# A change to a kernel

A Trainium2 kernel in raw Bass. Each change is traced through the code before it is run; then its result is given, and at the end why.

## The inputs

The reference program's inputs, by name, type and shape:

~~~text
x: float32 [4, 512, 512]
itok_BxS_13_99985: int32 [4, 512]
ctx_2048: float32 [4, 512, 512]
g_xattn: float32 [1]
g_ffn: float32 [1]
L0_ffn_W_base: float32 [512, 512]
L0_ffn_b_base: float32 [512]
L0_ffn_A_s: float32 [512, 16]
L0_ffn_B_s: float32 [16, 512]
L0_ffn_A_r: float32 [6, 512, 16]
L0_ffn_B_r: float32 [6, 16, 512]
L0_ffn_W_router: float32 [512, 6]
L0_ffn_b_router: float32 [6]
~~~

## The kernel

This version passes the check below. Parts that the changes do not touch are left out, as marked.

~~~python
from contextlib import ExitStack
import concourse.bass as bass
from concourse import mybir
ALU = mybir.AluOpType
ACT = mybir.ActivationFunctionType
AX = mybir.AxisListType
F32 = mybir.dt.float32
F32R = mybir.dt.float32r
F16 = mybir.dt.float16
I32 = mybir.dt.int32
P = 128
VOCAB = 25000
EPS = 1e-5
TOP_K = 2
EXTRA_AT = 12
def build_block(nc, x, ids, ct, gates, w_ffn, w_up, b_router, out):
    N, D = x.shape
    S = ct.shape[0]
    KC = D // P
    TILES = N // P
    EXTRAS = S - 1
    ITEMS = TILES + EXTRAS
    TPP = N // P
    PER_EXPERT = VOCAB // S
    E = b_router.shape[0]
    LORA = w_up.shape[0] - 1
    R = LORA // (E + 1)
    WN = w_ffn.shape[1]
    NA = (WN // 2 + 1) // 2 * 2
    NB = WN - NA
    BB = D - NA
    HR = BB + LORA
    assert NA <= 512 and NB <= 512 and LORA + 1 <= P and ITEMS == 19 and TILES == 16
    def tile_position(t):
        return t if t < EXTRA_AT else t + EXTRAS
    with ExitStack() as ctx:
        def sb(name, shape, dt=F32):
            return ctx.enter_context(nc.sbuf_tensor(name, shape, dt))
        def bank(name):
            return ctx.enter_context(nc.psum_tensor(name, [P, 512], F32))
        def sem(name):
            return ctx.enter_context(nc.semaphore(name))
        xg = sb("xg", [P, ITEMS * D])
        ct_split = sb("ct_split", [P, S * KC * 2 * D], F32R)
        ct_stage = sb("ct_stage", [P, 2, KC, D])
        w_stage = sb("w_stage", [P, KC, WN])
        w_split = sb("w_split", [P, KC, 2, WN], F32R)
        up_stage = sb("up_stage", [P, D])
        up_split = sb("up_split", [P, 2, D], F32R)
        h = sb("h", [P, D])
        hT = sb("hT", [P, 2, D], F32R)
        silu = sb("silu", [P, D])
        act = sb("act", [P, D])
        actT = sb("actT", [P, 2, D], F32R)
# ... lines 55 to 63 left out
        before = sb("before", [P, P], F16)
        ones = sb("ones", [P, P], F16)
        first_row = sb("first_row", [P, P], F16)
        iota_row = sb("iota_row", [P, P], F16)
# ... lines 68 to 79 left out
        slot_lo = sb("slot_lo", [P, TPP], I32)
# ... lines 81 to 85 left out
        lo_onehot = sb("lo_onehot", [P, TPP, P], F16)
# ... lines 87 to 97 left out
        gates_t = sb("gates_t", [P, 2])
        br = sb("br", [P, E])
# ... lines 100 to 110 left out
        z_ps, hT_ps, actT_ps, y_ps = bank("z_ps"), bank("hT_ps"), bank("actT_ps"), bank("y_ps")
        ffn_a = [bank("ffn_a0"), bank("ffn_a1")]
        ffn_b = [bank("ffn_b0"), bank("ffn_b1")]
        hwT_ps = actT_ps
        sort_ps, perm_ps, lead_ps = ffn_a[0], ffn_a[1], ffn_b[0]
        ids_loaded, gates_loaded, br_loaded = sem("ids_loaded"), sem("gates_loaded"), sem("br_loaded")
        ct_loaded = [sem(f"ct_loaded{s}") for s in range(S)]
        w_loaded, up_loaded = sem("w_loaded"), sem("up_loaded")
# ... lines 119 to 121 left out
        consts_ready = sem("consts_ready")
        pool_step = sem("pool_step")
        dve_step = sem("dve_step")
        gates_ready = sem("gates_ready")
        totals_ready, bases_done = sem("totals_ready"), sem("bases_done")
        perm_in_ready, perm_done = sem("perm_in_ready"), sem("perm_done")
        rows_ready, keys_ready, lead_done, tables_ready = (
            sem("rows_ready"), sem("keys_ready"), sem("lead_done"), sem("tables_ready"))
        ct_hi_ready, ct_lo_ready = sem("ct_hi_ready"), sem("ct_lo_ready")
        w_hi_ready, w_lo_ready = sem("w_hi_ready"), sem("w_lo_ready")
        stats_ready, rstd_ready, h_ready = sem("stats_ready"), sem("rstd_ready"), sem("h_ready")
        hT_done, hT_hi_ready, hT_lo_ready = sem("hT_done"), sem("hT_hi_ready"), sem("hT_lo_ready")
        z_done, silu_ready, act_ready = sem("z_done"), sem("silu_ready"), sem("act_ready")
# ... lines 135 to 139 left out
        ffn_done, max_ready, exp_ready = sem("ffn_done"), sem("max_ready"), sem("exp_ready")
        hw_ready, hwT_done, hwT_hi_ready, hwT_lo_ready = (
            sem("hw_ready"), sem("hwT_done"), sem("hwT_hi_ready"), sem("hwT_lo_ready"))
        up_done, out_ready = sem("up_done"), sem("out_ready")
        bn_ready, bn2_ready = sem("bn_ready"), sem("bn2_ready")
        router_step = sem("router_step")
        block = ctx.enter_context(nc.Block())
        CONSTS = 12
        def cols(tensor, position, width=D):
            return tensor[:, bass.ds(position * width, width)]
        @block.sync
        def _(sp):
            sp.dma_start(ids_sb[:], ids.rearrange("(p c) -> p c", c=TPP)).then_inc(ids_loaded, 16)
            sp.dma_start(gates_raw[:], gates.partition_broadcast(P)).then_inc(gates_loaded, 16)
            for s in range(S):
                if s >= 2:
                    sp.wait_ge(ct_hi_ready, s - 1)
                    sp.wait_ge(ct_lo_ready, s - 1)
                sp.dma_start(ct_stage[:, s % 2],
                             ct[s].rearrange("(k p) n -> p k n", p=P)).then_inc(ct_loaded[s], 16)
            sp.dma_start(w_stage[:], w_ffn.rearrange("(k p) n -> p k n", p=P)).then_inc(w_loaded, 16)
            sp.wait_ge(consts_ready, CONSTS)
            sp.dma_start(up_stage[0:LORA + 1, :], w_up).then_inc(up_loaded, 16)
            sp.dma_start(br[:], b_router.partition_broadcast(P)).then_inc(br_loaded, 16)
            for q in range(ITEMS):
                sp.wait_ge(x_landed[q], 16)
                sp.sem_inc(x_ready, 1)
            sp.wait_ge(out_stored, 16 * TILES)
        @block.gpsimd
        def _(pool):
            nc.gpsimd.memset(before[:], 1.0).then_inc(pool_step, 1)
            nc.gpsimd.memset(scan_keep[:], 1.0).then_inc(pool_step, 1)
            nc.gpsimd.iota(iota_row[:], [[1, P]], base=0, channel_multiplier=0,
                           allow_small_or_imprecise_dtypes=True).then_inc(consts_ready, 1)
            nc.gpsimd.iota(no_key[:, 0, :], [[1, TPP]], base=0, channel_multiplier=TPP,
                           allow_small_or_imprecise_dtypes=True).then_inc(consts_ready, 1)
            nc.gpsimd.iota(tile_starts[:], [[P, TILES - 1]], base=P, channel_multiplier=0,
                           allow_small_or_imprecise_dtypes=True).then_inc(consts_ready, 1)
# ... lines 178 to 187 left out
            nc.gpsimd.affine_select(out=before[:], in_=before[:], compare_op=ALU.is_gt, fill=0.0,
                                    base=0, pattern=[[1, P]], channel_multiplier=-1
                                    ).then_inc(consts_ready, 1)
            keep = scan_keep[:].rearrange("p (s c) -> p s c", c=TPP)
            nc.gpsimd.affine_select(out=keep, in_=keep, compare_op=ALU.is_gt, fill=0.0, base=0,
                                    pattern=[[0, S], [1, TPP]], channel_multiplier=0
                                    ).then_inc(consts_ready, 1)
            pool.wait_ge(pool_step, 4)
            nc.gpsimd.affine_select(out=ident[:], in_=ident[:], compare_op=ALU.not_equal, fill=1.0,
                                    base=0, pattern=[[-1, P]], channel_multiplier=1
                                    ).then_inc(consts_ready, 1)
            nc.gpsimd.affine_select(out=pair_least[:], in_=pair_least[:], compare_op=ALU.is_ge,
                                    fill=-1.5e-38, base=0, pattern=[[-1, E], [1, E]],
                                    channel_multiplier=0).then_inc(consts_ready, 1)
            nc.gpsimd.memset(up_stage[:], 0.0).then_inc(consts_ready, 1)
            nc.gpsimd.memset(minus_half[:], -0.5).then_inc(consts_ready, 1)
            pool.wait_ge(consts_ready, CONSTS)
            def root(n, done, step):
                nc.gpsimd.tensor_scalar(var_eps[:], stats[:, 1:2], EPS, 1.0, ALU.add, ALU.mult
                                        ).then_inc(pool_step, 1)
                pool.wait_ge(pool_step, step)
                nc.gpsimd.tensor_tensor(rstd[:], var_eps[:], minus_half[:], ALU.pow).then_inc(done, 1)
                pool.wait_ge(done, n + 1)
            AHEAD = 3
            pool.wait_ge(rows_ready, 1)
            for q in range(ITEMS + AHEAD):
                if q < ITEMS:
# ... lines 215 to 218 left out
                if n >= 0:
                    pool.wait_ge(stats_ready, n + 1)
                    root(n, rstd_ready, 4 + n + 1)
            LAG = 4
            for n in range(TILES + LAG):
                if n < TILES:
                    pool.wait_ge(stats2_ready, n + 1)
                    root(n, rstd2_ready, 4 + ITEMS + n + 1)
                t = n - LAG
                if t >= 0:
                    q = tile_position(t)
                    pool.wait_ge(out_ready, t + 1)
                    nc.gpsimd.indirect_dma_start(
                        out, bass.IndirectOffsetOnAxis(row_index[:, q:q + 1], 0), cols(xg, q), None
                    ).then_inc(out_stored, 16)
        @block.scalar
        def _(act_e):
            act_e.wait_ge(gates_loaded, 16)
            nc.scalar.activation(gates_t[:], gates_raw[:], ACT.Tanh).then_inc(gates_ready, 1)
            for s in range(S):
                act_e.wait_ge(ct_loaded[s], 16)
                dst = cols(ct_split, s, KC * 2 * D).rearrange("p (k h n) -> p k h n", k=KC, h=2)
                nc.scalar.activation(dst[:, :, 0, :], ct_stage[:, s % 2], ACT.Copy
                                     ).then_inc(ct_hi_ready, 1)
            act_e.wait_ge(w_loaded, 16)
            nc.scalar.activation(w_split[:, :, 0, :], w_stage[:], ACT.Copy).then_inc(w_hi_ready, 1)
            act_e.wait_ge(up_loaded, 16)
            nc.scalar.activation(up_split[:, 0], up_stage[:], ACT.Copy).then_inc(w_hi_ready, 1)
            def hT_hi(q):
                act_e.wait_ge(hT_done, q + 1)
                nc.scalar.activation(hT[:, 0], hT_ps[:], ACT.Copy).then_inc(hT_hi_ready, 1)
            def item(q, last=False):
                act_e.wait_ge(z_done, q + 1)
                nc.scalar.activation(silu[:], z_ps[:], ACT.Silu).then_inc(silu_ready, 1)
                if not last:
                    hT_hi(q + 1)
                act_e.wait_ge(actT_done, q + 1)
                nc.scalar.activation(actT[:, 0], actT_ps[:], ACT.Copy).then_inc(actT_hi_ready, 1)
            def h2T_hi(l, parity):
                act_e.wait_ge(h2T_done, l + 1)
                nc.scalar.activation(h2T[:, parity, 0], hT_ps[:], ACT.Copy).then_inc(h2T_hi_ready, 1)
            def expo(l):
                act_e.wait_ge(max_ready, l + 1)
                nc.scalar.activation(expd[:], logits[:], ACT.Exp, bias=neg_max[:],
                                     accum_out=exp_sum[:]).then_inc(exp_ready, 1)
            def hwT_hi(l):
                act_e.wait_ge(hwT_done, l + 1)
                nc.scalar.activation(hwT[:, 0], hwT_ps[:, 0:P], ACT.Copy).then_inc(hwT_hi_ready, 1)
            hT_hi(0)
            with act_e.Fori(0, ITEMS - 1) as q:
                item(q)
            q = ITEMS - 1
            act_e.wait_ge(z_done, q + 1)
            nc.scalar.activation(silu[:], z_ps[:], ACT.Silu).then_inc(silu_ready, 1)
            h2T_hi(0, 0)
            act_e.wait_ge(actT_done, q + 1)
            nc.scalar.activation(actT[:, 0], actT_ps[:], ACT.Copy).then_inc(actT_hi_ready, 1)
            h2T_hi(1, 1)
            def tile(l, parity):
                expo(l - 1)
                h2T_hi(l + 1, 1 - parity)
                hwT_hi(l - 1)
            with act_e.Fori(1, TILES - 2, 2) as l:
                tile(l, 1)
                tile(l + 1, 0)
            for l in (TILES - 1, TILES):
                expo(l - 1)
                hwT_hi(l - 1)
        @block.tensor
        def _(pe):
            pe.wait_ge(consts_ready, CONSTS)
            pe.wait_ge(totals_ready, 1)
            nc.tensor.matmul(sort_ps[:, 0:S], before[:], totals[:], start=True, stop=False)
            nc.tensor.matmul(sort_ps[:, 0:S], ones[:], totals_before[:], start=False, stop=True)
            nc.tensor.matmul(sort_ps[:, S:2 * S], ones[:], totals_before[:], start=True, stop=True
                             ).then_inc(bases_done, 1)
            pe.wait_ge(perm_in_ready, 1)
            for c in range(TPP):
                last = nc.tensor.matmul(perm_ps[:, 0:2 * ITEMS], lo_onehot[:, c, :],
                                        item_vals[:, c].rearrange("p a b -> p (a b)"),
                                        start=(c == 0), stop=(c == TPP - 1))
            last.then_inc(perm_done, 1)
            pe.wait_ge(keys_ready, 1)
            nc.tensor.matmul(lead_ps[:, 0:ITEMS], first_row[:], row_key[:], start=True, stop=True
                             ).then_inc(lead_done, 1)
            def split_product(ps, lhs, rhs, k, first, last, lhs_chunk=True):
                at = slice(k * P, (k + 1) * P)
                nc.tensor.matmul(ps, lhs[:, 0, at], rhs(0), start=first, stop=False)
                nc.tensor.matmul(ps, lhs[:, 0, at], rhs(1), start=False, stop=False)
                return nc.tensor.matmul(ps, lhs[:, 1, at], rhs(0), start=False, stop=last)
            def transpose_chunks(ps, src):
                for k in range(KC):
                    at = slice(k * P, (k + 1) * P)
                    last = nc.tensor.transpose(ps[:, at], src[:, at], ident[:])
                return last
            def expert_product(ps, lhs, key):
                for k in range(KC):
                    last = split_product(
                        ps[:], lhs,
                        lambda part: ct_split[:, bass.ds(((key * KC + k) * 2 + part) * D, D)],
                        k, k == 0, k == KC - 1)
                return last
            def key_of(q):
                return pe.value_load(key_table[0:1, bass.ds(q, 1)], min_val=0, max_val=S - 1)
            def transpose_h(q):
                pe.wait_ge(h_ready, q + 1)
                transpose_chunks(hT_ps, h).then_inc(hT_done, 1)
            def product_z(q):
                pe.wait_ge(hT_hi_ready, q + 1)
                pe.wait_ge(hT_lo_ready, q + 1)
                expert_product(z_ps, hT, key_of(q)).then_inc(z_done, 1)
            def product_y(q):
                pe.wait_ge(actT_hi_ready, q + 1)
                pe.wait_ge(actT_lo_ready, q + 1)
                expert_product(y_ps, actT, key_of(q)).then_inc(y_done, 1)
            def transpose_act(q):
                pe.wait_ge(act_ready, q + 1)
                transpose_chunks(actT_ps, act).then_inc(actT_done, 1)
            def transpose_h2(l):
                pe.wait_ge(h2_ready, l + 1)
                transpose_chunks(hT_ps, h).then_inc(h2T_done, 1)
            def ffn_chunks(l, parity, ks):
                lhs = h2T[:, parity]
                for k in ks:
                    split_product(ffn_a[parity][:, 0:NA], lhs,
                                  lambda part: w_split[:, k, part, 0:NA], k, k == 0, k == KC - 1)
                    last = split_product(ffn_b[parity][:, 0:NB], lhs,
                                         lambda part: w_split[:, k, part, NA:WN], k, k == 0, k == KC - 1)
                return last
            def ffn_begin(l, parity):
                pe.wait_ge(h2T_hi_ready, l + 1)
                pe.wait_ge(h2T_lo_ready, l + 1)
                ffn_chunks(l, parity, (0, 1))
            def transpose_hw(l):
                pe.wait_ge(hw_ready, l + 1)
                nc.tensor.transpose(hwT_ps[:, 0:P], hw[:], ident[:]).then_inc(hwT_done, 1)
            def product_up(l, parity):
                pe.wait_ge(hwT_hi_ready, l + 1)
                pe.wait_ge(hwT_lo_ready, l + 1)
                for ps, lo_col, hi_col in ((ffn_a[parity], 0, NA), (ffn_b[parity], NA, D)):
                    for left, right in ((0, 0), (0, 1), (1, 0)):
                        last = nc.tensor.matmul(ps[:, 0:hi_col - lo_col], hwT[:, left],
                                                up_split[:, right, lo_col:hi_col],
                                                start=False, stop=(left == 1), skip_group_check=True)
                last.then_inc(up_done, 1)
            transpose_h(0)
            pe.wait_ge(ct_hi_ready, S)
            pe.wait_ge(ct_lo_ready, S)
            pe.wait_ge(tables_ready, 1)
            product_z(0)
            transpose_h(1)
            transpose_act(0)
            product_z(1)
            transpose_h(2)
            product_y(0)
            transpose_act(1)
            with pe.Fori(2, ITEMS - 1) as q:
                product_z(q)
                transpose_h(q + 1)
                pe.wait_ge(x2_ready, q - 1)
                product_y(q - 1)
                transpose_act(q)
            product_z(ITEMS - 1)
            transpose_h2(0)
            pe.wait_ge(x2_ready, ITEMS - 2)
            product_y(ITEMS - 2)
            transpose_act(ITEMS - 1)
            pe.wait_ge(w_hi_ready, 2)
            pe.wait_ge(w_lo_ready, 2)
            ffn_begin(0, 0)
            transpose_h2(1)
            ffn_chunks(0, 0, (2, 3)).then_inc(ffn_done, 1)
            pe.wait_ge(x2_ready, ITEMS - 1)
            product_y(ITEMS - 1)
            def tile(l, parity, bank_used=True, ahead=True):
                if bank_used:
                    pe.wait_ge(out_ready, l - 1)
                ffn_begin(l, parity)
                if ahead:
                    transpose_h2(l + 1)
                ffn_chunks(l, parity, (2,))
                transpose_hw(l - 1)
                ffn_chunks(l, parity, (3,)).then_inc(ffn_done, 1)
                product_up(l - 1, 1 - parity)
            tile(1, 1, bank_used=False)
            with pe.Fori(2, TILES - 3, 2) as l:
                tile(l, 0)
# ... lines 406 to 411 left out
        def _(dve):
            steps = [0]
            def after(ins):
                steps[0] += 1
                ins.then_inc(dve_step, 1)
                dve.wait_ge(dve_step, steps[0])
# ... lines 418 to 425 left out
            after(nc.vector.memset(hw[:], 0.0))
            nc.vector.memset(hw[:, LORA:LORA + 1], 1.0)
            after(nc.vector.memset(first_row[0:1, :], 1.0))
            dve.wait_ge(ids_loaded, 16)
            for s in range(1, S):
                last = ts(at_least[:, s, :], ids_sb[:], float(PER_EXPERT * (S - s)), None, ALU.is_lt)
            after(last)
            after(tt(onehot[:], at_least[:, 0:S, :], at_least[:, 1:S + 1, :], ALU.subtract))
            dve.wait_ge(consts_ready, CONSTS)
            after(nc.vector.tensor_tensor_scan(
                rank[:].rearrange("p s c -> p (s c)"), scan_keep[:],
                onehot[:].rearrange("p s c -> p (s c)"), 0.0, ALU.mult, ALU.add))
            cp(totals[:], rank[:, :, TPP - 1])
            nc.vector.tensor_tensor_scan(
                totals_before[:, 1:S], scan_ones[:, 1:S], rank[:, 0:S - 1, TPP - 1], 0.0,
                ALU.mult, ALU.add).then_inc(totals_ready, 1)
            after(nc.vector.tensor_reduce(no_key[:, 1, :], at_least[:, 1:S, :].rearrange("p s c -> p c s"),
                                          axis=AX.X, op=ALU.add))
# ... lines 444 to 455 left out
            for a in range(2):
                tt(item_vals[:, :, a, :], in_item[:],
                   no_key[:, a, :].unsqueeze(2).to_broadcast([P, TPP, ITEMS]), ALU.mult)
            tt(lo_onehot[:], iota_row[:].unsqueeze(1).to_broadcast([P, TPP, P]),
               slot_lo[:].unsqueeze(2).to_broadcast([P, TPP, P]), ALU.is_equal).then_inc(perm_in_ready, 1)
            dve.wait_ge(perm_done, 1)
            cp(row_index[:], perm_ps[:, 0:ITEMS]).then_inc(rows_ready, 1)
            cp(row_key[:], perm_ps[:, ITEMS:2 * ITEMS]).then_inc(keys_ready, 1)
            after(ts(past_extras[:], item_tile[:], float(EXTRA_AT), float(EXTRAS), ALU.is_ge, ALU.mult))
            tt(target_table[:], item_tile[:], past_extras[:], ALU.add)
            dve.wait_ge(lead_done, 1)
            after(cp(item_key[:], lead_ps[:, 0:ITEMS]))
            extra = slice(EXTRA_AT, EXTRA_AT + EXTRAS)
            after(tt(starts_inside[:], item_key[:, extra], extra_key[:], ALU.not_equal))
            after(cp(item_key[:, extra], extra_key[:]))
            cp(key_table[:], item_key[:]).then_inc(tables_ready, 1)
            after(tt(gate_mask[:], row_key[:], item_key[:], ALU.is_equal))
            after(tt(gate_mask[:, extra], gate_mask[:, extra], starts_inside[:], ALU.mult))
            dve.wait_ge(gates_ready, 1)
            after(ts(gate_mask[:], gate_mask[:], gates_t[:, 0:1], None, ALU.mult))
            def item_stats(q):
                dve.wait_ge(x_ready, q + 1)
                nc.vector.bn_stats(bn[:], cols(xg, q)).then_inc(bn_ready, 1)
            def aggregate(done):
                nc.vector.bn_aggr(stats[:], bn[:]).then_inc(done, 1)
            def item_norm(q):
                dve.wait_ge(rstd_ready, q + 1)
                ts(h[:], cols(xg, q), stats[:, 0:1], rstd[:],
                   ALU.subtract, ALU.mult).then_inc(h_ready, 1)
            def hT_lo(q):
                dve.wait_ge(hT_hi_ready, q + 1)
                tt(hT[:, 1], hT_ps[:], hT[:, 0].bitcast(F32), ALU.subtract).then_inc(hT_lo_ready, 1)
            def activate(q, bn_sem=None, bn_count=0):
                if bn_sem is not None:
                    dve.wait_ge(bn_sem, bn_count)
                dve.wait_ge(silu_ready, q + 1)
                tt(act[:], z_ps[:], silu[:], ALU.mult).then_inc(act_ready, 1)
            def actT_lo(q):
                dve.wait_ge(actT_hi_ready, q + 1)
                tt(actT[:, 1], actT_ps[:], actT[:, 0].bitcast(F32), ALU.subtract).then_inc(actT_lo_ready, 1)
            def add_product(q, target):
                dve.wait_ge(y_done, q + 1)
                rows = cols(xg, target)
                nc.vector.scalar_tensor_tensor(rows, y_ps[:], gate_mask[:, bass.ds(q, 1)], rows,
                                               ALU.mult, ALU.add).then_inc(x2_ready, 1)
            def target_of(q):
                return dve.value_load(target_table[0:1, bass.ds(q, 1)], min_val=0, max_val=ITEMS - 1)
            def ct_lo(s):
                dve.wait_ge(ct_hi_ready, s + 1)
                dst = cols(ct_split, s, KC * 2 * D).rearrange("p (k h n) -> p k h n", k=KC, h=2)
                tt(dst[:, :, 1, :], ct_stage[:, s % 2], dst[:, :, 0, :].bitcast(F32), ALU.subtract
                   ).then_inc(ct_lo_ready, 1)
            ct_lo(0)
            ct_lo(1)
            item_stats(0)
            dve.wait_ge(bn_ready, 1)
            aggregate(stats_ready)
            ct_lo(2)
            item_norm(0)
            item_stats(1)
            dve.wait_ge(bn_ready, 2)
            aggregate(stats_ready)
            ct_lo(3)
            hT_lo(0)
            item_norm(1)
            dve.wait_ge(w_hi_ready, 2)
            tt(w_split[:, :, 1, :], w_stage[:], w_split[:, :, 0, :].bitcast(F32), ALU.subtract
               ).then_inc(w_lo_ready, 1)
            tt(up_split[:, 1], up_stage[:], up_split[:, 0].bitcast(F32), ALU.subtract
               ).then_inc(w_lo_ready, 1)
            def item(q, first=False):
                item_stats(q + 2)
                activate(q, bn_ready, q + 3)
                aggregate(stats_ready)
                hT_lo(q + 1)
                item_norm(q + 2)
                if not first:
                    add_product(q - 1, target_of(q - 1))
                actT_lo(q)
            item(0, first=True)
            with dve.Fori(1, EXTRA_AT + 1) as q:
                item(q)
            dve.wait_ge(x_ready, ITEMS)
            with dve.Fori(EXTRA_AT + 1, ITEMS - 2) as q:
                dve.wait_ge(x2_ready, q - 1)
                item(q)
            def tile_stats(p):
                nc.vector.bn_stats(bn[:], cols(xg, p)).then_inc(bn2_ready, 1)
            def tile_norm(l, p):
                dve.wait_ge(rstd2_ready, l + 1)
                ts(h[:], cols(xg, p), stats[:, 0:1], rstd[:],
                   ALU.subtract, ALU.mult).then_inc(h2_ready, 1)
            def h2T_lo(l, parity):
                dve.wait_ge(h2T_hi_ready, l + 1)
                tt(h2T[:, parity, 1], hT_ps[:], h2T[:, parity, 0].bitcast(F32), ALU.subtract
                   ).then_inc(h2T_lo_ready, 1)
            RSTEPS = 7
            def route(l, parity):
                ps = ffn_b[parity]
                n = [l * RSTEPS]
                def done(ins):
                    n[0] = n[0] + 1
                    ins.then_inc(router_step, 1)
                    dve.wait_ge(router_step, n[0])
                dve.wait_ge(ffn_done, l + 1)
                done(tt(logits[:], ps[:, HR:HR + E], br[:], ALU.add))
                nc.vector.tensor_reduce(neg_max[:], logits[:], axis=AX.X, op=ALU.max, negate=True
                                        ).then_inc(max_ready, 1)
                done(tt(pair_diff[:], logits[:].unsqueeze(1).to_broadcast([P, E, E]),
                        logits[:].unsqueeze(2).to_broadcast([P, E, E]), ALU.subtract))
                done(tt(beats[:], pair_diff[:], pair_least[:], ALU.is_gt))
                done(nc.vector.tensor_reduce(beaten_by[:], beats[:], axis=AX.X, op=ALU.add))
                dve.wait_ge(exp_ready, l + 1)
                nc.vector.reciprocal(exp_inv[:], exp_sum[:]).then_inc(router_step, 1)
                n[0] = n[0] + 1
                done(nc.vector.scalar_tensor_tensor(chosen[:], beaten_by[:], float(TOP_K), expd[:],
                                                    ALU.is_lt, ALU.mult))
                done(ts(weights[:, 1:], chosen[:], exp_inv[:], None, ALU.mult))
                tt(hw[:, 0:LORA].rearrange("p (e r) -> p e r", r=R),
                   ps[:, BB:BB + LORA].rearrange("p (e r) -> p e r", r=R),
                   weights[:].unsqueeze(2).to_broadcast([P, E + 1, R]), ALU.mult).then_inc(hw_ready, 1)
            def hwT_lo(l):
                dve.wait_ge(hwT_hi_ready, l + 1)
                tt(hwT[:, 1], hwT_ps[:, 0:P], hwT[:, 0].bitcast(F32), ALU.subtract
                   ).then_inc(hwT_lo_ready, 1)
            def finish(l, p, parity):
                dve.wait_ge(up_done, l + 1)
                for ps, lo_col, hi_col in ((ffn_a[parity], 0, NA), (ffn_b[parity], NA, D)):
                    rows = xg[:, bass.ds(p * D + lo_col, hi_col - lo_col)]
                    last = nc.vector.scalar_tensor_tensor(rows, ps[:, 0:hi_col - lo_col], gates_t[:, 1:2], rows,
                                                          ALU.mult, ALU.add)
                last.then_inc(out_ready, 1)
            q = ITEMS - 2
            dve.wait_ge(x2_ready, q - 1)
            tile_stats(0)
# ... lines 591 to 608 left out
            tile_norm(2, 2)
            dve.wait_ge(br_loaded, 16)
            add_product(q, q)
            def tile(l, parity, finish_at=None, ahead_at=None, lo=True):
                route(l - 1, 1 - parity)
                if ahead_at is not None:
                    tile_stats(ahead_at)
                    dve.wait_ge(bn2_ready, l + 3)
                if finish_at is not None:
                    finish(l - 2, finish_at, parity)
                if ahead_at is not None:
                    aggregate(stats2_ready)
                if lo:
                    h2T_lo(l + 1, 1 - parity)
                if ahead_at is not None:
                    tile_norm(l + 2, ahead_at)
                hwT_lo(l - 1)
            tile(1, 1, ahead_at=3)
            dve.wait_ge(x2_ready, ITEMS)
            with dve.Fori(2, EXTRA_AT - 3, 2) as l:
                tile(l, 0, l - 2, l + 2)
                tile(l + 1, 1, l - 1, l + 3)
            with dve.Fori(EXTRA_AT - 2, TILES - 3, 2) as l:
                tile(l, 0, l - 2, l + 2 + EXTRAS)
                tile(l + 1, 1, l - 1, l + 3 + EXTRAS)
            tile(TILES - 2, 0, tile_position(TILES - 4))
            tile(TILES - 1, 1, tile_position(TILES - 3), lo=False)
            tile(TILES, 0, tile_position(TILES - 2), lo=False)
            finish(TILES - 1, tile_position(TILES - 1), 1)
def kernel(x, itok_BxS_13_99985, ctx_2048, g_xattn, g_ffn, L0_ffn_W_base, L0_ffn_b_base, L0_ffn_A_s,
           L0_ffn_B_s, L0_ffn_A_r, L0_ffn_B_r, L0_ffn_W_router, L0_ffn_b_router):
    import concourse.bacc as bacc
    import numpy as np
    from concourse.bass_utils import run_bass_kernel_spmd
    D = x.shape[-1]
    arrays = {
        "x_rows": np.asarray(x).reshape(-1, D),
        "ids": np.asarray(itok_BxS_13_99985).reshape(-1),
        "ct": np.asarray(ctx_2048)[::-1].transpose(0, 2, 1),
        "gates": np.concatenate([np.asarray(g_xattn), np.asarray(g_ffn)]),
        "w_ffn": np.concatenate(
            [np.asarray(L0_ffn_W_base), np.asarray(L0_ffn_A_s),
             np.asarray(L0_ffn_A_r).transpose(1, 0, 2).reshape(D, -1), np.asarray(L0_ffn_W_router)], axis=1),
        "w_up": np.concatenate(
            [np.asarray(L0_ffn_B_s), np.asarray(L0_ffn_B_r).reshape(-1, D),
             np.asarray(L0_ffn_b_base)[None]], axis=0),
        "b_router": np.asarray(L0_ffn_b_router),
    }
    arrays = {name: np.ascontiguousarray(a) for name, a in arrays.items()}
    nc = bacc.Bacc("TRN2", target_bir_lowering=False, num_devices=1)
    args = [nc.dram_tensor(name, a.shape, mybir.dt.from_np(a.dtype), kind="ExternalInput").ap()
            for name, a in arrays.items()]
    out = nc.dram_tensor("out", arrays["x_rows"].shape, F32, kind="ExternalOutput").ap()
    build_block(nc, args[0], args[1], args[2], args[3], args[4], args[5], args[6], out)
    r = run_bass_kernel_spmd(nc, [arrays], core_ids=[0])
    return r.results[0]["out"].reshape(x.shape)
~~~

## The check

Each version is built for the chip and then run in the instruction-level simulator with its race detector on. The run must end, and the outputs must be finite and agree with the reference within bounds. A version can fail by a data race, a semaphore race, a deadlock, NaN or inf, wrong values, a read of memory that it has not written, or a refusal by the build. The simulator fills memory that was never written with NaN and refuses most reads of bytes that still belong to an earlier tile.

## Change 1, to the kernel above

~~~diff
--- before.py
+++ after.py
@@ -42,12 +42,13 @@
             return ctx.enter_context(nc.semaphore(name))
         xg = sb("xg", [P, ITEMS * D])
         ct_split = sb("ct_split", [P, S * KC * 2 * D], F32R)
-        ct_stage = sb("ct_stage", [P, 2, KC, D])
-        w_stage = sb("w_stage", [P, KC, WN])
-        w_split = sb("w_split", [P, KC, 2, WN], F32R)
-        up_stage = sb("up_stage", [P, D])
+        ct_stage = sb("ct_stage", [P, S, KC, D])
+        w_split = sb("w_split", [P, KC * 2 * WN], F32R)
         up_split = sb("up_split", [P, 2, D], F32R)
+        w_stage = ct_stage[:, 0:2].rearrange("p s k n -> p (s k n)")[:, 0:KC * WN]
+        up_stage = ct_stage[:, 2, 0, :]
         h = sb("h", [P, D])
+        scaled = sb("scaled", [P, D])
         hT = sb("hT", [P, 2, D], F32R)
         silu = sb("silu", [P, D])
         act = sb("act", [P, D])
@@ -123,6 +124,7 @@
         pool_step = sem("pool_step")
         dve_step = sem("dve_step")
         gates_ready = sem("gates_ready")
+        up_zeroed = sem("up_zeroed")
         totals_ready, bases_done = sem("totals_ready"), sem("bases_done")
         perm_in_ready, perm_done = sem("perm_in_ready"), sem("perm_done")
         rows_ready, keys_ready, lead_done, tables_ready = (
@@ -140,11 +142,11 @@
         ffn_done, max_ready, exp_ready = sem("ffn_done"), sem("max_ready"), sem("exp_ready")
         hw_ready, hwT_done, hwT_hi_ready, hwT_lo_ready = (
             sem("hw_ready"), sem("hwT_done"), sem("hwT_hi_ready"), sem("hwT_lo_ready"))
-        up_done, out_ready = sem("up_done"), sem("out_ready")
+        up_done, scaled_ready, out_ready = sem("up_done"), sem("scaled_ready"), sem("out_ready")
         bn_ready, bn2_ready = sem("bn_ready"), sem("bn2_ready")
         router_step = sem("router_step")
         block = ctx.enter_context(nc.Block())
-        CONSTS = 12
+        CONSTS = 11
         def cols(tensor, position, width=D):
             return tensor[:, bass.ds(position * width, width)]
         @block.sync
@@ -152,15 +154,13 @@
             sp.dma_start(ids_sb[:], ids.rearrange("(p c) -> p c", c=TPP)).then_inc(ids_loaded, 16)
             sp.dma_start(gates_raw[:], gates.partition_broadcast(P)).then_inc(gates_loaded, 16)
             for s in range(S):
-                if s >= 2:
-                    sp.wait_ge(ct_hi_ready, s - 1)
-                    sp.wait_ge(ct_lo_ready, s - 1)
-                sp.dma_start(ct_stage[:, s % 2],
-                             ct[s].rearrange("(k p) n -> p k n", p=P)).then_inc(ct_loaded[s], 16)
-            sp.dma_start(w_stage[:], w_ffn.rearrange("(k p) n -> p k n", p=P)).then_inc(w_loaded, 16)
-            sp.wait_ge(consts_ready, CONSTS)
+                sp.dma_start(ct_stage[:, s], ct[s].rearrange("(k p) n -> p k n", p=P)).then_inc(ct_loaded[s], 16)
+            sp.dma_start(br[:], b_router.partition_broadcast(P)).then_inc(br_loaded, 16)
+            sp.wait_ge(ct_lo_ready, 2)
+            sp.dma_start(w_stage.rearrange("p (k n) -> p k n", k=KC),
+                         w_ffn.rearrange("(k p) n -> p k n", p=P)).then_inc(w_loaded, 16)
+            sp.wait_ge(up_zeroed, 1)
             sp.dma_start(up_stage[0:LORA + 1, :], w_up).then_inc(up_loaded, 16)
-            sp.dma_start(br[:], b_router.partition_broadcast(P)).then_inc(br_loaded, 16)
             for q in range(ITEMS):
                 sp.wait_ge(x_landed[q], 16)
                 sp.sem_inc(x_ready, 1)
@@ -199,7 +199,6 @@
             nc.gpsimd.affine_select(out=pair_least[:], in_=pair_least[:], compare_op=ALU.is_ge,
                                     fill=-1.5e-38, base=0, pattern=[[-1, E], [1, E]],
                                     channel_multiplier=0).then_inc(consts_ready, 1)
-            nc.gpsimd.memset(up_stage[:], 0.0).then_inc(consts_ready, 1)
             nc.gpsimd.memset(minus_half[:], -0.5).then_inc(consts_ready, 1)
             pool.wait_ge(consts_ready, CONSTS)
             def root(n, done, step):
@@ -219,7 +218,7 @@
                 if n >= 0:
                     pool.wait_ge(stats_ready, n + 1)
                     root(n, rstd_ready, 4 + n + 1)
-            LAG = 4
+            LAG = 3
             for n in range(TILES + LAG):
                 if n < TILES:
                     pool.wait_ge(stats2_ready, n + 1)
@@ -227,6 +226,9 @@
                 t = n - LAG
                 if t >= 0:
                     q = tile_position(t)
+                    pool.wait_ge(scaled_ready, 2 * (t + 1))
+                    nc.gpsimd.tensor_tensor(cols(xg, q), scaled[:], cols(xg, q), ALU.add
+                                            ).then_inc(out_ready, 1)
                     pool.wait_ge(out_ready, t + 1)
                     nc.gpsimd.indirect_dma_start(
                         out, bass.IndirectOffsetOnAxis(row_index[:, q:q + 1], 0), cols(xg, q), None
@@ -235,15 +237,14 @@
         def _(act_e):
             act_e.wait_ge(gates_loaded, 16)
             nc.scalar.activation(gates_t[:], gates_raw[:], ACT.Tanh).then_inc(gates_ready, 1)
+            nc.scalar.preload_act_table(ACT.Silu)
             for s in range(S):
                 act_e.wait_ge(ct_loaded[s], 16)
                 dst = cols(ct_split, s, KC * 2 * D).rearrange("p (k h n) -> p k h n", k=KC, h=2)
-                nc.scalar.activation(dst[:, :, 0, :], ct_stage[:, s % 2], ACT.Copy
-                                     ).then_inc(ct_hi_ready, 1)
-            act_e.wait_ge(w_loaded, 16)
-            nc.scalar.activation(w_split[:, :, 0, :], w_stage[:], ACT.Copy).then_inc(w_hi_ready, 1)
-            act_e.wait_ge(up_loaded, 16)
-            nc.scalar.activation(up_split[:, 0], up_stage[:], ACT.Copy).then_inc(w_hi_ready, 1)
+                nc.scalar.activation(dst[:, :, 0, :], ct_stage[:, s], ACT.Copy).then_inc(ct_hi_ready, 1)
+            def w_hi(k):
+                nc.scalar.activation(w_split[:, bass.ds(k * 2 * WN, WN)], cols(w_stage, k, WN), ACT.Copy
+                                     ).then_inc(w_hi_ready, 1)
             def hT_hi(q):
                 act_e.wait_ge(hT_done, q + 1)
                 nc.scalar.activation(hT[:, 0], hT_ps[:], ACT.Copy).then_inc(hT_hi_ready, 1)
@@ -264,26 +265,44 @@
             def hwT_hi(l):
                 act_e.wait_ge(hwT_done, l + 1)
                 nc.scalar.activation(hwT[:, 0], hwT_ps[:, 0:P], ACT.Copy).then_inc(hwT_hi_ready, 1)
+            def scale_out(l, parity):
+                act_e.wait_ge(up_done, l + 1)
+                for ps, lo_col, hi_col in ((ffn_a[parity], 0, NA), (ffn_b[parity], NA, D)):
+                    nc.scalar.activation(scaled[:, lo_col:hi_col], ps[:, 0:hi_col - lo_col], ACT.Copy,
+                                         scale=gates_t[:, 1:2]).then_inc(scaled_ready, 1)
             hT_hi(0)
-            with act_e.Fori(0, ITEMS - 1) as q:
+            item(0)
+            act_e.wait_ge(w_loaded, 16)
+            with act_e.Fori(1, 1 + KC) as q:
+                item(q)
+                w_hi(q - 1)
+            act_e.wait_ge(up_loaded, 16)
+            nc.scalar.activation(up_split[:, 0], up_stage, ACT.Copy).then_inc(w_hi_ready, 1)
+            with act_e.Fori(1 + KC, ITEMS - 1) as q:
                 item(q)
             q = ITEMS - 1
             act_e.wait_ge(z_done, q + 1)
             nc.scalar.activation(silu[:], z_ps[:], ACT.Silu).then_inc(silu_ready, 1)
+            nc.scalar.preload_act_table(ACT.Exp)
             h2T_hi(0, 0)
             act_e.wait_ge(actT_done, q + 1)
             nc.scalar.activation(actT[:, 0], actT_ps[:], ACT.Copy).then_inc(actT_hi_ready, 1)
             h2T_hi(1, 1)
-            def tile(l, parity):
-                expo(l - 1)
-                h2T_hi(l + 1, 1 - parity)
-                hwT_hi(l - 1)
-            with act_e.Fori(1, TILES - 2, 2) as l:
-                tile(l, 1)
-                tile(l + 1, 0)
-            for l in (TILES - 1, TILES):
+            def tile(l, parity, scaled_used=True, ahead=True):
                 expo(l - 1)
                 hwT_hi(l - 1)
+                if ahead:
+                    h2T_hi(l + 1, 1 - parity)
+                if scaled_used:
+                    act_e.wait_ge(out_ready, l - 1)
+                scale_out(l - 1, 1 - parity)
+            tile(1, 1, scaled_used=False)
+            with act_e.Fori(2, TILES - 3, 2) as l:
+                tile(l, 0)
+                tile(l + 1, 1)
+            tile(TILES - 2, 0)
+            tile(TILES - 1, 1, ahead=False)
+            tile(TILES, 0, ahead=False)
         @block.tensor
         def _(pe):
             pe.wait_ge(consts_ready, CONSTS)
@@ -292,8 +311,8 @@
             nc.tensor.matmul(sort_ps[:, 0:S], ones[:], totals_before[:], start=False, stop=True)
             nc.tensor.matmul(sort_ps[:, S:2 * S], ones[:], totals_before[:], start=True, stop=True
                              ).then_inc(bases_done, 1)
-            pe.wait_ge(perm_in_ready, 1)
             for c in range(TPP):
+                pe.wait_ge(perm_in_ready, c + 1)
                 last = nc.tensor.matmul(perm_ps[:, 0:2 * ITEMS], lo_onehot[:, c, :],
                                         item_vals[:, c].rearrange("p a b -> p (a b)"),
                                         start=(c == 0), stop=(c == TPP - 1))
@@ -323,10 +342,10 @@
             def transpose_h(q):
                 pe.wait_ge(h_ready, q + 1)
                 transpose_chunks(hT_ps, h).then_inc(hT_done, 1)
-            def product_z(q):
+            def product_z(q, key=None):
                 pe.wait_ge(hT_hi_ready, q + 1)
                 pe.wait_ge(hT_lo_ready, q + 1)
-                expert_product(z_ps, hT, key_of(q)).then_inc(z_done, 1)
+                expert_product(z_ps, hT, key_of(q) if key is None else key).then_inc(z_done, 1)
             def product_y(q):
                 pe.wait_ge(actT_hi_ready, q + 1)
                 pe.wait_ge(actT_lo_ready, q + 1)
@@ -337,13 +356,16 @@
             def transpose_h2(l):
                 pe.wait_ge(h2_ready, l + 1)
                 transpose_chunks(hT_ps, h).then_inc(h2T_done, 1)
+            def w_cols(k, part, lo_col, hi_col):
+                at = (k * 2 + part) * WN
+                return w_split[:, at + lo_col:at + hi_col]
             def ffn_chunks(l, parity, ks):
                 lhs = h2T[:, parity]
                 for k in ks:
                     split_product(ffn_a[parity][:, 0:NA], lhs,
-                                  lambda part: w_split[:, k, part, 0:NA], k, k == 0, k == KC - 1)
+                                  lambda part: w_cols(k, part, 0, NA), k, k == 0, k == KC - 1)
                     last = split_product(ffn_b[parity][:, 0:NB], lhs,
-                                         lambda part: w_split[:, k, part, NA:WN], k, k == 0, k == KC - 1)
+                                         lambda part: w_cols(k, part, NA, WN), k, k == 0, k == KC - 1)
                 return last
             def ffn_begin(l, parity):
                 pe.wait_ge(h2T_hi_ready, l + 1)
@@ -362,12 +384,15 @@
                                                 start=False, stop=(left == 1), skip_group_check=True)
                 last.then_inc(up_done, 1)
             transpose_h(0)
+            pe.wait_ge(tables_ready, 1)
+            key = key_of(0)
+            pe.wait_ge(ct_hi_ready, key + 1)
+            pe.wait_ge(ct_lo_ready, key + 1)
+            product_z(0, key)
+            transpose_h(1)
+            transpose_act(0)
             pe.wait_ge(ct_hi_ready, S)
             pe.wait_ge(ct_lo_ready, S)
-            pe.wait_ge(tables_ready, 1)
-            product_z(0)
-            transpose_h(1)
-            transpose_act(0)
             product_z(1)
             transpose_h(2)
             product_y(0)
@@ -383,8 +408,8 @@
             pe.wait_ge(x2_ready, ITEMS - 2)
             product_y(ITEMS - 2)
             transpose_act(ITEMS - 1)
-            pe.wait_ge(w_hi_ready, 2)
-            pe.wait_ge(w_lo_ready, 2)
+            pe.wait_ge(w_hi_ready, KC + 1)
+            pe.wait_ge(w_lo_ready, KC + 1)
             ffn_begin(0, 0)
             transpose_h2(1)
             ffn_chunks(0, 0, (2, 3)).then_inc(ffn_done, 1)
@@ -392,14 +417,14 @@
             product_y(ITEMS - 1)
             def tile(l, parity, bank_used=True, ahead=True):
                 if bank_used:
-                    pe.wait_ge(out_ready, l - 1)
+                    pe.wait_ge(scaled_ready, 2 * (l - 1))
                 ffn_begin(l, parity)
                 if ahead:
                     transpose_h2(l + 1)
+                transpose_hw(l - 1)
                 ffn_chunks(l, parity, (2,))
-                transpose_hw(l - 1)
+                product_up(l - 1, 1 - parity)
                 ffn_chunks(l, parity, (3,)).then_inc(ffn_done, 1)
-                product_up(l - 1, 1 - parity)
             tile(1, 1, bank_used=False)
             with pe.Fori(2, TILES - 3, 2) as l:
                 tile(l, 0)
@@ -426,6 +451,11 @@
             after(nc.vector.memset(hw[:], 0.0))
             nc.vector.memset(hw[:, LORA:LORA + 1], 1.0)
             after(nc.vector.memset(first_row[0:1, :], 1.0))
+            def ct_lo(s):
+                dve.wait_ge(ct_hi_ready, s + 1)
+                dst = cols(ct_split, s, KC * 2 * D).rearrange("p (k h n) -> p k h n", k=KC, h=2)
+                tt(dst[:, :, 1, :], ct_stage[:, s], dst[:, :, 0, :].bitcast(F32), ALU.subtract
+                   ).then_inc(ct_lo_ready, 1)
             dve.wait_ge(ids_loaded, 16)
             for s in range(1, S):
                 last = ts(at_least[:, s, :], ids_sb[:], float(PER_EXPERT * (S - s)), None, ALU.is_lt)
@@ -456,11 +486,13 @@
             for a in range(2):
                 tt(item_vals[:, :, a, :], in_item[:],
                    no_key[:, a, :].unsqueeze(2).to_broadcast([P, TPP, ITEMS]), ALU.mult)
-            tt(lo_onehot[:], iota_row[:].unsqueeze(1).to_broadcast([P, TPP, P]),
-               slot_lo[:].unsqueeze(2).to_broadcast([P, TPP, P]), ALU.is_equal).then_inc(perm_in_ready, 1)
+            for c in range(TPP):
+                ts(lo_onehot[:, c, :], iota_row[:], slot_lo[:, c:c + 1], None, ALU.is_equal
+                   ).then_inc(perm_in_ready, 1)
             dve.wait_ge(perm_done, 1)
             cp(row_index[:], perm_ps[:, 0:ITEMS]).then_inc(rows_ready, 1)
             cp(row_key[:], perm_ps[:, ITEMS:2 * ITEMS]).then_inc(keys_ready, 1)
+            ct_lo(0)
             after(ts(past_extras[:], item_tile[:], float(EXTRA_AT), float(EXTRAS), ALU.is_ge, ALU.mult))
             tt(target_table[:], item_tile[:], past_extras[:], ALU.add)
             dve.wait_ge(lead_done, 1)
@@ -500,29 +532,23 @@
                                                ALU.mult, ALU.add).then_inc(x2_ready, 1)
             def target_of(q):
                 return dve.value_load(target_table[0:1, bass.ds(q, 1)], min_val=0, max_val=ITEMS - 1)
-            def ct_lo(s):
-                dve.wait_ge(ct_hi_ready, s + 1)
-                dst = cols(ct_split, s, KC * 2 * D).rearrange("p (k h n) -> p k h n", k=KC, h=2)
-                tt(dst[:, :, 1, :], ct_stage[:, s % 2], dst[:, :, 0, :].bitcast(F32), ALU.subtract
-                   ).then_inc(ct_lo_ready, 1)
-            ct_lo(0)
+            def first_rows(q):
+                item_stats(q)
+                dve.wait_ge(bn_ready, q + 1)
+                aggregate(stats_ready)
+            def w_lo(k):
+                dve.wait_ge(w_hi_ready, k + 1)
+                tt(w_split[:, bass.ds((k * 2 + 1) * WN, WN)], cols(w_stage, k, WN),
+                   w_split[:, bass.ds(k * 2 * WN, WN)].bitcast(F32), ALU.subtract).then_inc(w_lo_ready, 1)
+            first_rows(0)
             ct_lo(1)
-            item_stats(0)
-            dve.wait_ge(bn_ready, 1)
-            aggregate(stats_ready)
+            item_norm(0)
+            first_rows(1)
+            hT_lo(0)
             ct_lo(2)
-            item_norm(0)
-            item_stats(1)
-            dve.wait_ge(bn_ready, 2)
-            aggregate(stats_ready)
+            nc.vector.memset(up_stage, 0.0).then_inc(up_zeroed, 1)
+            item_norm(1)
             ct_lo(3)
-            hT_lo(0)
-            item_norm(1)
-            dve.wait_ge(w_hi_ready, 2)
-            tt(w_split[:, :, 1, :], w_stage[:], w_split[:, :, 0, :].bitcast(F32), ALU.subtract
-               ).then_inc(w_lo_ready, 1)
-            tt(up_split[:, 1], up_stage[:], up_split[:, 0].bitcast(F32), ALU.subtract
-               ).then_inc(w_lo_ready, 1)
             def item(q, first=False):
                 item_stats(q + 2)
                 activate(q, bn_ready, q + 3)
@@ -533,7 +559,12 @@
                     add_product(q - 1, target_of(q - 1))
                 actT_lo(q)
             item(0, first=True)
-            with dve.Fori(1, EXTRA_AT + 1) as q:
+            with dve.Fori(1, 1 + KC) as q:
+                item(q)
+                w_lo(q - 1)
+            dve.wait_ge(w_hi_ready, KC + 1)
+            tt(up_split[:, 1], up_stage, up_split[:, 0].bitcast(F32), ALU.subtract).then_inc(w_lo_ready, 1)
+            with dve.Fori(1 + KC, EXTRA_AT + 1) as q:
                 item(q)
             dve.wait_ge(x_ready, ITEMS)
             with dve.Fori(EXTRA_AT + 1, ITEMS - 2) as q:
@@ -578,13 +609,6 @@
                 dve.wait_ge(hwT_hi_ready, l + 1)
                 tt(hwT[:, 1], hwT_ps[:, 0:P], hwT[:, 0].bitcast(F32), ALU.subtract
                    ).then_inc(hwT_lo_ready, 1)
-            def finish(l, p, parity):
-                dve.wait_ge(up_done, l + 1)
-                for ps, lo_col, hi_col in ((ffn_a[parity], 0, NA), (ffn_b[parity], NA, D)):
-                    rows = xg[:, bass.ds(p * D + lo_col, hi_col - lo_col)]
-                    last = nc.vector.scalar_tensor_tensor(rows, ps[:, 0:hi_col - lo_col], gates_t[:, 1:2], rows,
-                                                          ALU.mult, ALU.add)
-                last.then_inc(out_ready, 1)
             q = ITEMS - 2
             dve.wait_ge(x2_ready, q - 1)
             tile_stats(0)
@@ -609,32 +633,29 @@
             tile_norm(2, 2)
             dve.wait_ge(br_loaded, 16)
             add_product(q, q)
-            def tile(l, parity, finish_at=None, ahead_at=None, lo=True):
+            def tile(l, parity, ahead_at=None, lo=True):
                 route(l - 1, 1 - parity)
                 if ahead_at is not None:
                     tile_stats(ahead_at)
                     dve.wait_ge(bn2_ready, l + 3)
-                if finish_at is not None:
-                    finish(l - 2, finish_at, parity)
+                hwT_lo(l - 1)
                 if ahead_at is not None:
                     aggregate(stats2_ready)
                 if lo:
                     h2T_lo(l + 1, 1 - parity)
                 if ahead_at is not None:
                     tile_norm(l + 2, ahead_at)
-                hwT_lo(l - 1)
             tile(1, 1, ahead_at=3)
             dve.wait_ge(x2_ready, ITEMS)
             with dve.Fori(2, EXTRA_AT - 3, 2) as l:
-                tile(l, 0, l - 2, l + 2)
-                tile(l + 1, 1, l - 1, l + 3)
+                tile(l, 0, l + 2)
+                tile(l + 1, 1, l + 3)
             with dve.Fori(EXTRA_AT - 2, TILES - 3, 2) as l:
-                tile(l, 0, l - 2, l + 2 + EXTRAS)
-                tile(l + 1, 1, l - 1, l + 3 + EXTRAS)
-            tile(TILES - 2, 0, tile_position(TILES - 4))
-            tile(TILES - 1, 1, tile_position(TILES - 3), lo=False)
-            tile(TILES, 0, tile_position(TILES - 2), lo=False)
-            finish(TILES - 1, tile_position(TILES - 1), 1)
+                tile(l, 0, l + 2 + EXTRAS)
+                tile(l + 1, 1, l + 3 + EXTRAS)
+            tile(TILES - 2, 0)
+            tile(TILES - 1, 1, lo=False)
+            tile(TILES, 0, lo=False)
 def kernel(x, itok_BxS_13_99985, ctx_2048, g_xattn, g_ffn, L0_ffn_W_base, L0_ffn_b_base, L0_ffn_A_s,
            L0_ffn_B_s, L0_ffn_A_r, L0_ffn_B_r, L0_ffn_W_router, L0_ffn_b_router):
     import concourse.bacc as bacc
~~~

### Trace

1. Hunks in order, with sizes. `ITEMS == 19` and `TILES == 16` give EXTRAS = 3 and S = 4; `(0, 1)` and `(2, 3)` in the FFN calls cover KC = 4, so D = 512.
 - Buffers: `ct_stage` grows to S slots; `w_stage` becomes a view of slots 0 and 1, `up_stage` a view of slot 2, chunk 0; `w_split` is flat; `scaled` is new.
 - Semaphores: `up_zeroed` and `scaled_ready` are new; CONSTS goes from 12 to 11.
 - SP: the ct loads lose their waits; the br load moves up; `ct_lo_ready >= 2` precedes the w load, `up_zeroed >= 1` the up load.
 - Pool: the `up_stage` memset goes; LAG is 3; Pool adds `scaled` into `xg`.
 - ACT: table preloads, `w_hi(k)` inside the item loop, `scale_out`.
 - PE: per-column `perm_in_ready`, early `product_z(0, key)`, KC + 1 weight counts, a new order in `tile`.
 - DVE: `ct_lo` defined earlier; `ct_lo(0)` moved up; `first_rows`, `w_lo`, the memset of `up_stage`; `finish` removed.

2. Space. `ct_stage` goes from 2·4·512·4 = 16,384 bytes to 32,768. `scaled` adds 2,048. The old `w_stage` (4·WN·4 bytes) and `up_stage` (2,048) go away. With `NA <= 512` and `NB <= 512`, WN is at most 1024, so KC·WN is at most 4096 elements, exactly two slots; the view fits. Net growth is below 16 KiB; a total cannot be formed because allocations are left out.

3. CONSTS. Exactly one `consts_ready` increment is removed, the Pool memset of `up_stage`. 12 − 1 = 11, so the count agrees.

4. Aliased staging. Does the w load overwrite ct data still to be read? `sp.wait_ge(ct_lo_ready, 2)` needs `ct_lo(0)` and `ct_lo(1)`, and each waited `ct_hi_ready, s + 1`. Both readers of slots 0 and 1 are therefore finished. For slot 2, the DVE memset follows `ct_lo(2)` on the in-order Vector queue, and `ct_lo(2)` waited for `ct_hi_ready >= 3`. The up DMA waits for `up_zeroed`. The data hazards are covered, at the price of making SP depend on DVE progress.

5. What does SP do after those waits? The order of its stream is: four ct loads, br load, `sp.wait_ge(ct_lo_ready, 2)`, w load, `sp.wait_ge(up_zeroed, 1)`, up load, and only then
 `sp.wait_ge(x_landed[q], 16)` / `sp.sem_inc(x_ready, 1)`.
 So no increment of `x_ready` printed can happen before `ct_lo_ready` has reached 2 and `up_zeroed` has reached 1.

6. Who raises `ct_lo_ready`? Only `ct_lo(s)` on DVE, once each. DVE's stream after the sort is: `perm_in_ready` increments, `wait_ge(perm_done, 1)`, `row_index`, `row_key`, `ct_lo(0)` (value 1), key tables, gate mask, `first_rows(0)`, then `ct_lo(1)`.
 `first_rows(0)` begins with `item_stats(0)`, whose first line is `dve.wait_ge(x_ready, q + 1)`, i.e. `x_ready >= 1`.

7. Does anything let DVE pass? With `ct_lo_ready` = 1, SP stands at `wait_ge(ct_lo_ready, 2)` and `x_ready` is 0. DVE stands at `x_ready >= 1`, and `ct_lo(1)` is behind that wait in its own stream. The Trainium skill describes each engine as having its own instruction stream and program counter, so DVE does not step past a wait to reach `ct_lo(1)`. The circle is SP → `ct_lo(1)` → `item_stats(0)` → `x_ready` → SP.

8. Could another line raise either semaphore? The left-out Pool lines sit among the constants and in the gather loop that feeds `x_landed`; the printed SP loop is what turns 19 landings into 19 `x_ready` increments, and `dve.wait_ge(x_ready, ITEMS)` matches that total. An unseen extra increment would break this count's meaning. `ct_lo` cannot be called in DVE lines 444 to 455, which are unchanged: in the earlier version its definition stood after them. Lines 591 to 608 lie behind the blocked wait. No printed line opens the circle.

9. The earlier version for comparison: SP waited `ct_lo_ready` only up to 2 (s = 3), while DVE ran `ct_lo(0)` and `ct_lo(1)` before `item_stats(0)`. SP's w and up loads waited for no DVE row work. Both `ct_lo(1)`'s position and SP's new waits are needed for the circle.

10. Even past the first circle a second one stands. `up_zeroed` comes after `item_norm(0)`, `first_rows(1)`, `hT_lo(0)` and `ct_lo(2)`, all needing `x_ready` of 1 or 2, while SP still precedes its loop by `wait_ge(up_zeroed, 1)`.

11. Is something met before the block? The sort's one-hot now uses `slot_lo[:, c:c + 1]`, int32, as a per-partition scalar. The skill's VectorE text lets a [P, 1] operand be read at its own dtype and converted, and values below 128 are exact. Column c is signalled as `perm_in_ready` c + 1 and PE waits for c + 1; `item_vals` is written earlier on the same in-order queue. The sort finishes, so the block is reached.

12. Tail, briefly. PE `tile(l)` reuses bank parity after `scaled_ready >= 2(l − 1)`, which means tile l − 2 is scaled. ACT overwrites `scaled` for tile l − 1 after `out_ready >= l − 1`, meaning Pool has added tile l − 2. Pool's add takes only SBUF operands, `scaled` and `xg`. For t = 15, Pool wants `scaled_ready` 32, and 16 calls of two increments give 32. The hand-off holds, with LAG 3 needing only tile n − 3 scaled at step n.

13. `w_hi(k)` runs after items 1 to 4, `w_lo(k)` waits for k + 1, and the up split is number 5 = KC + 1 on both sides; PE waits for 5. These counts agree, but no engine gets that far.

14. Weighing. The circle of steps 5 to 7 does not depend on timing: the printed program order of two engines fixes it on every schedule, and it comes before any row is normalised. A refusal of an unfamiliar call such as `preload_act_table` is only conceivable and has no support in the lines. The forecast is a deadlock, with SP stuck on `ct_lo_ready >= 2` and DVE on `x_ready >= 1`.

Verdict before the run: it deadlocks (chance of passing: 3 in 100).

### Result

The version deadlocked.

~~~text
DeadlockException: Deadlock detected!
simulate(): machine quiescent with 31 timeline(s) still parked — deadlock:
  core 0 I-140: parked on SemWait { wait: SyncWait { sync_type: semaphore, id: 147, ant_name: Some("stats_ready"), wait_mode: sem_ge_imm, wait_value: Some(1), wait_reg: None }, receive_overhead_ns: 35 }
  core 0 I-1839: parked on SemWait { wait: SyncWait { sync_type: semaphore, id: 128, ant_name: Some("x_ready"), wait_mode: sem_ge_imm, wait_value: Some(1), wait_reg: None }, receive_overhead_ns: 7 }
  core 0 I-469: parked on SemWait { wait: SyncWait { sync_type: semaphore, id: 150, ant_name: Some("hT_done"), wait_mode: sem_ge_imm, wait_value: Some(1), wait_reg: None }, receive_overhead_ns: 8 }
[cut]
~~~

## Trying a fix

Steps 5 to 7 found it: I-1839, parked on `x_ready` >= 1, is DVE in `item_stats(0)`; `stats_ready` and `hT_done` follow; the rest is cut. Because of step 10, two `x_ready` increments must precede SP's staging waits; DVE's order can stay.

~~~diff
--- before.py
+++ after.py
@@ -157,4 +157,7 @@
                 sp.dma_start(ct_stage[:, s], ct[s].rearrange("(k p) n -> p k n", p=P)).then_inc(ct_loaded[s], 16)
             sp.dma_start(br[:], b_router.partition_broadcast(P)).then_inc(br_loaded, 16)
+            for q in range(2):
+                sp.wait_ge(x_landed[q], 16)
+                sp.sem_inc(x_ready, 1)
             sp.wait_ge(ct_lo_ready, 2)
             sp.dma_start(w_stage.rearrange("p (k n) -> p k n", k=KC),
@@ -162,5 +165,5 @@
             sp.wait_ge(up_zeroed, 1)
             sp.dma_start(up_stage[0:LORA + 1, :], w_up).then_inc(up_loaded, 16)
-            for q in range(ITEMS):
+            for q in range(2, ITEMS):
                 sp.wait_ge(x_landed[q], 16)
                 sp.sem_inc(x_ready, 1)
~~~

With two rows reported, DVE reaches `ct_lo(1)` and then the `up_stage` memset, neither of which needs a third row; SP then issues both loads and reports the other 17, total 19. The left-out gather likely fetches rows 0 and 1 before any stats wait. No space is added. The main risk is a fault never reached before, such as the tail's `scaled` hand-off or the scaled Copy; its printed counts agree, so a pass is favoured. Chance of passing: 82 in 100.

The patched version failed with a data race.

~~~text
RaceCondition: Single-core race (core 0)
WRITE(ct_stage) without proper synchronization with prior op READ(ct_stage) which is DVE instruction #65, but this WRITE is only synchronized with DVE instructions through #62.
Prior Instruction I-1853 : DVE TensorTensor wait:S[ct_hi_ready]>=3 out=[dt.float32r@ct_split_set+8704:[[16384, 128], [1024, 4], [1, 512]]] in=[dt.float32@ct_stage_set+4096:[[8192, 128], [1, 2048]], dt.float32@ct_split_set+8192:[[16384, 128], [1024, 4], [1, 512]]] op=AluOpType.subtract  update:S[ct_lo_ready]++1
Current Instruction I-1854 : DVE Memset out=[dt.float32@ct_stage_set+4096:[[8192, 128], [1, 512]]] mode=Const constant=0  update:S[up_zeroed]++1
~~~

### A second try, on top of the first

The first fault is gone: the run passes `x_ready` and reaches the memset, where a race that the deadlock hid shows. I-1854, the `up_stage` memset, zeroes 512 elements of `ct_stage` from offset 4096, slot 2's first chunk. I-1853, `ct_lo(2)`, reads 2048 elements from that offset. The reader is DVE instruction #65, yet the memset is synchronised only through #62. Step 4 took the in-order Vector queue as enough; the change's aliasing of `up_stage` with slot 2 and its memset without a wait set this off. The memset must wait for `ct_lo(2)` to complete. `ct_lo_ready` reaches 3 with that call, after `ct_lo(0)` and `ct_lo(1)`, so a wait for 3 supplies it. SP's w load already waits for its readers; the up load follows through `up_zeroed`.

~~~diff
--- before.py
+++ after.py
@@ -550,4 +550,5 @@
             hT_lo(0)
             ct_lo(2)
+            dve.wait_ge(ct_lo_ready, 3)
             nc.vector.memset(up_stage, 0.0).then_inc(up_zeroed, 1)
             item_norm(1)
~~~

The three increments belong to instructions already issued on DVE, so the wait cannot block for good; `ct_lo(3)` raises the count only after it. ACT's read of slot 2 is covered through `ct_hi_ready` 3. In the tail, `stats` reuse keeps its `bn2_ready` wait and `scaled` reuse its `out_ready` wait. What remains is the tail never yet run and PE's wait on the register value `key + 1`; neither shows a fault in the printed lines. Chance of passing: 82 in 100.

The patched version passed the check.

The run confirms that the patch cures both faults on the simulator; the patched version was not run on a chip. It keeps the change. What it gives up: the w load now also waits for two landed rows, though `ct_lo_ready` 2 needed one. "two `x_ready` increments must precede SP's staging waits" is true for `up_zeroed` alone. Row 2 is still signalled behind both loads. The landing of rows 0 and 1 was guessed from left-out lines.

## Why change 1 failed

The deciding rule comes from the program order of two engines, each with its own instruction stream. Before the change `ct_lo(0)` and `ct_lo(1)` ran ahead of `item_stats(0)`. A chip would hang too, since the waits close a circle on every schedule.

The second rule is the checker's: queue order alone does not order a Vector write after a Vector read of the same bytes. Before, Pool cleared a separate `up_stage`.

The trace in hindsight. Steps 5 to 7 decided it, with the right cause. The `x_ready` and `stats_ready` lines show that the sort of step 11 finished.

Step 9 is false in "Both `ct_lo(1)`'s position and SP's new waits are needed": the old Sync stream already waited for `ct_lo_ready` 2 (s = 3) before its `x_ready` loop, so moving `ct_lo(1)` behind `item_stats(0)` sufficed for that circle.

Step 4 is false in "The data hazards are covered": the first try's run refused the memset after `ct_lo(2)`. Between them stood queue order alone, and the skill's VectorE page says that an instruction not held starts earlier.

Step 10's second circle is real; the patched version opens it by signalling two rows first. Step 8 leaned on left-out lines. The hand-offs of steps 12 and 13 ran in the patched version and held.

To carry over. When staging loads on a queue gain waits, or the work that satisfies them moves later, list what that queue still has to signal behind the waits, and check that the awaited engine needs none of it first. When a buffer becomes a view of another, see that waits, direct or through other waits, or, for reads on the writer's own queue, an explicit drain put each new write after the old readers, for a Vector write the earlier reads on its own queue included.
